# A change to a kernel

A Trainium2 kernel in raw Bass. Each change is traced through the code before it is run; then its result is given, and at the end why.

## The inputs

From the reference program:

~~~python
kernel_name = 'mk_gps_d1_gnn_r32_6d92fe'
~~~

The reference program's inputs, by name, type and shape:

~~~text
x: float32 [625, 1024]
src: int32 [10000]
dst: int32 [10000]
L0_gnn_W: float32 [4, 1024, 256]
L0_gnn_a_l: float32 [4, 256]
L0_gnn_a_r: float32 [4, 256]
L0_mix_w_qkv: float32 [1024, 3072]
L0_mix_w_o: float32 [1024, 1024]
L0_ffn_weight: float32 [1024, 1024]
L0_ffn_bias: float32 [1024]
~~~

## The kernel

This version passes the check below. Parts that the changes do not touch are left out, as marked.

~~~python
import concourse.bass as bass
from concourse import mybir
from contextlib import ExitStack
def gps_layer(nc, x, edges, a_lr, weights, ffn_weights, bias, out):
    f32, f32r, bf16 = mybir.dt.float32, mybir.dt.float32r, mybir.dt.bfloat16
    f16, i16, i32, fp8 = mybir.dt.float16, mybir.dt.int16, mybir.dt.int32, mybir.dt.float8e4
    ALU, ACT = mybir.AluOpType, mybir.ActivationFunctionType
    AX = mybir.AxisListType
    ds = bass.ds
    N, D = x.shape
    P = 125
    NT = N // P
    KT = D // 128
    HEADS, F = 4, 256
    CH = 512
    DK, PAIR = 64, 128
    NPAIR = D // PAIR
    HP = NPAIR // 2
    E = edges.shape[1]
    ET = E // P
    SEG = ET // NT
    QUAD = 4
    HALF = (N + 1) // 2 + 1
    NPAD = 2 * ((N + 1) // 2)
    BASE = 4096
    GROUP_SEGS = [(0, 1), (2, 3), (4,)]
    NG = len(GROUP_SEGS)
    assert max(len(g) for g in GROUP_SEGS) * SEG * P < BASE and NT * P == N and ET * P == E
    MAGIC = 12582912.0
    NEG = -1.0e38
    NEG_FLOOR = -4.0e37
    SLOPE, LN_EPS, DEN_EPS = 0.2, 1e-5, 1e-6
    Z_CH, KV_CH, Q_CH = 2, 4, 2
    RQ = (Z_CH + KV_CH) * KT
    UPS = 2 * NT
    NU = D // CH * KT
    ctx = ExitStack()
    with ctx:
        base = (nc.sbuf_base + 31) // 32 * 32
        AREA = 60480
        RAW, WHI, WLO = 126016, 134208, 142400
        KVO, CNT, MSK, ELB, GAT = 150592, 154752, 161024, 167296, 172320
        PHI, TERN, TMP, FRAW, IOTA, END = 174752, 184992, 193184, 203424, 207520, 208800
        ctx.enter_context(nc.sbuf_tensor("arena", [128, END], mybir.dt.uint8))
        def at(name, shape, dtype, offset):
            return nc.alloc_sbuf_tensor_at(name, shape, dtype, offset=base + offset)
        def sb(name, shape, dtype=f32):
            return ctx.enter_context(nc.sbuf_tensor(name, shape, dtype))
        x_sb = at("x_sb", [P, NT, D], f32, 0)
        act_hi = at("act_hi", [128, KT, N], f32r, 20480)
        act_lo = at("act_lo", [128, KT, N], f32r, 40480)
        z_hi = at("z_hi", [P, NT, D], f32r, AREA)
        z_lo = at("z_lo", [P, NT, D], f32r, AREA + 20480)
        k_sb = at("k_sb", [P, NT, CH], f32, AREA + 40960)
        v_sb = at("v_sb", [P, NT, HP, PAIR + 1], f32, AREA + 51200)
        onehot_dst = at("onehot_dst", [P, SEG, NPAD], bf16, AREA)
        onehot_src = at("onehot_src", [P, SEG, HALF], bf16, AREA + 20032)
        csum = at("csum", [P, NT, HALF], f32, AREA + 32768)
        row_t_sb = at("row_t_sb", [128, 2, 4, P], f32, AREA + 40960)
        alr = at("alr", [P, 2, D], f32, AREA + 48512)
        edge_i = at("edge_i", [P, 2, ET], i32, AREA + 56704)
        half_i = at("half_i", [P, 2, ET], i32, AREA + 57344)
        dst_f = at("dst_f", [P, ET], f32, AREA + 57984)
        src_half = at("src_half", [P, ET], f32, AREA + 58304)
        src_worth = at("src_worth", [P, ET], f32, AREA + 58624)
        wo_hi = at("wo_hi", [128, KT, D], f32r, AREA)
        wo_lo = at("wo_lo", [128, KT, D], f32r, AREA + 32768)
        w_raw = at("w_raw", [128, QUAD, CH], f32, RAW)
        w_hi = at("w_hi", [128, QUAD, CH], f32r, WHI)
# ... lines 70 to 87 left out
        f_raw = at("f_raw", [128, 2, CH], f32, FRAW)
        above = at("above", [128, 2, CH], fp8, IOTA)
        bias_sb = at("bias_sb", [P, D], f32, PHI)
        quant_t = at("quant_t", [128, 2, KT, 128], bf16, PHI + 4096)
        tmp = at("tmp", [P, NT, CH], f32, TMP)
        unpack = at("unpack", [P, NT, HALF], f32, TMP)
        rows = at("rows", [P, 2, D], f32, TMP)
        iota = at("iota", [P, NPAD], f16, IOTA)
        ident = sb("ident", [128, 128])
        ones = sb("ones", [128, 128])
        zeros = sb("zeros", [P, P], f16)
        bn = sb("bn", [P, 2, 6])
        mv = sb("mv", [P, NT, 2])
        ln = sb("ln", [P, NT, 9])
        elr = sb("elr", [P, NT, 2 * HEADS])
        sm = sb("sm", [P, UPS, 6])
        ssum = sb("ssum", [P, UPS])
        rsum = sb("rsum", [P, UPS])
        den = sb("den", [P, 2, 2 * NPAIR])
        amax = sb("amax", [P, NT + 1])
        gmax = sb("gmax", [1, 1])
        abs_sum = sb("abs_sum", [128, NU + 1])
        scales = sb("scales", [128, 8])
        ps = ctx.enter_context(nc.psum_tensor("ps", [128, 8, 512], f32))
        pt_ps = ps[:, 5:7, :].rearrange("p b (c q) -> p (b c) q", q=128)
        AGG = 7
        def sem(name):
            return ctx.enter_context(nc.semaphore(name))
        edges_in, alr_in, bias_in = sem("edges_in"), sem("alr_in"), sem("bias_in")
        row_t_in = sem("row_t_in")
        x_in = [sem(f"x_in{t}") for t in range(NT)]
        raw_in = [sem(f"raw_in{s}") for s in range(QUAD)]
# ... lines 120 to 123 left out
        oh_ready, oh_used = sem("oh_ready"), sem("oh_used")
        count_done = sem("count_done")
        bank_free = sem("bank_free")
        ln_a, ln_std = sem("ln_a"), sem("ln_std")
# ... lines 128 to 149 left out
        wo_done, x1, centred_in = sem("wo_done"), sem("x1"), sem("centred_in")
# ... lines 151 to 154 left out
        LNS = 10
        ELS = 4
        EL0 = 1 + Z_CH * NT * ELS
        QT_STEP = 2 * KT - NT
        TERN_FIRST = 6
        NUNIT = HEADS * NT
        UNIT_STEPS = [5, 6, 7, 9, 10, 11, 12, 13, 14, 15]
        EL_STEP = 3
        def unit(u):
            return u // NT, u % NT
        def stream_q(i):
            return RQ + i if i < QUAD else RQ + QUAD + 2 * (i - QUAD) + 1
        def stream_o(i):
            return RQ + QUAD + 2 * i if i < NU - QUAD else RQ + NU + i
        NSTREAM = RQ + 2 * NU
        EARLY = RQ + QUAD
        block = ctx.enter_context(nc.Block())
        @block.sync
        def _(sp):
            sp.dma_start(edge_i[:], edges.rearrange("a (p t) -> p a t", p=P)).then_inc(edges_in, 16)
            for t in range(NT):
                sp.dma_start(x_sb[:, t, :], x[t * P:(t + 1) * P, :]).then_inc(x_in[t], 16)
                if t < QUAD:
                    sp.dma_start(w_raw[:, t, :], weights[t]).then_inc(raw_in[t], 16)
            sp.dma_start(alr[:], bass.AP(a_lr.tensor, 0, [[0, P], [1, 2 * D]])).then_inc(alr_in, 16)
            def load_quad(q):
                for s in range(QUAD):
                    sp.wait_ge(w_ready, q * QUAD + (s + 1 - QUAD))
                    sp.dma_start(w_raw[:, s, :], weights[ds(q * QUAD + s, 1)].rearrange("a p n -> p (a n)"))\
                      .then_inc(raw_in[s], 16)
            for s in range(2):
                sp.dma_start(f_raw[:, s, :], ffn_weights[s]).then_inc(f_in[s], 16)
            with sp.Fori(1, NU // 2) as h:
                for s in range(2):
                    sp.wait_ge(f_abs, h * 2 + (s - 1))
                    sp.dma_start(f_raw[:, s, :], ffn_weights[ds(h * 2 + s, 1)].rearrange("a p n -> p (a n)"))\
                      .then_inc(f_in[s], 16)
            for s in range(2):
                sp.wait_ge(f_abs, NU + s - 1)
                sp.dma_start(f_raw[:, s, :], ffn_weights[s]).then_inc(f_in[s], 16)
            QA = EARLY // QUAD + 1
            with sp.Fori(1, QA) as q:
                load_quad(q)
            with sp.Fori(QA, NSTREAM // QUAD) as q:
                load_quad(q)
                for s in range(2):
                    u = (q - QA) * 2 + (s + 2)
                    sp.wait_ge(f_tern, u - 1)
                    sp.dma_start(f_raw[:, s, :], ffn_weights[ds(u, 1)].rearrange("a p n -> p (a n)"))\
                      .then_inc(f_in[s], 16)
            for u in range(2 + 2 * (NSTREAM // QUAD - QA), NU):
                sp.wait_ge(f_tern, u - 1)
                sp.dma_start(f_raw[:, u % 2, :], ffn_weights[u]).then_inc(f_in[u % 2], 16)
            sp.wait_ge(qt_done, 2 * NT)
            sp.dma_start(bias_sb[:], bass.AP(bias.tensor, 0, [[0, P], [1, D]])).then_inc(bias_in, 16)
            for t in range(NT):
                for c in range(2):
                    sp.wait_ge(y_ready, 2 * t + c + 1)
                    sp.dma_start(out[t * P:(t + 1) * P, c * CH:(c + 1) * CH],
                                 x_sb[:, t, c * CH:(c + 1) * CH]).then_inc(stored, 16)
            sp.wait_ge(stored, 16 * 2 * NT)
        @block.gpsimd
        def _(pool):
            pool.iota(iota[:], [[1, NPAD]], base=0, channel_multiplier=0,
                      allow_small_or_imprecise_dtypes=True).then_inc(consts, 1)
            pool.memset(zeros[:], 0.0).then_inc(consts, 1)
            pool.memset(ones[:], 1.0).then_inc(consts, 1)
            pool.memset(ident[:], 0.0).then_inc(consts, 1)
            pool.wait_ge(consts, 4)
            pool.affine_select(out=ident[:], in_=ident[:], compare_op=ALU.not_equal, fill=1.0, base=0,
                               pattern=[[-1, 128]], channel_multiplier=1).then_inc(consts, 1)
            pool.memset(kv_blocks[:], 0.0).then_inc(kv_zero, 1)
            def lo_quad(q):
                for s in range(QUAD):
                    pool.wait_ge(w_hi_ready, q * QUAD + (s + 1))
                    pool.tensor_tensor(w_lo[:, s, :], w_raw[:, s, :], w_hi[:, s, :].bitcast(f32),
                                       ALU.subtract).then_inc(w_ready, 1)
            lo_quad(0)
            for t in range(NT):
                for b in range(2):
                    pool.wait_ge(row_t_in, 2 * t + b + 1)
                    sl = (slice(None), slice(4 * b, 4 * b + 4), slice(t * P, (t + 1) * P))
                    pool.tensor_tensor(act_lo[sl], row_t_sb[:, b, :, :], act_hi[sl].bitcast(f32),
                                       ALU.subtract).then_inc(act_ready, 1)
            with pool.Fori(1, EARLY // QUAD) as q:
                lo_quad(q)
            def lo_q(i):
                pool.wait_ge(w_hi_ready, stream_q(i) + 1)
                pool.tensor_tensor(w_lo[:, i % QUAD, :], w_raw[:, stream_q(i) % QUAD, :],
                                   w_hi[:, i % QUAD, :].bitcast(f32), ALU.subtract).then_inc(w_ready, 1)
            def lo_o(i):
                c, k = i // KT, i % KT
                pool.wait_ge(w_hi_ready, stream_o(i) + 1)
                pool.tensor_tensor(wo_lo[:, k, c * CH:(c + 1) * CH], w_raw[:, stream_o(i) % QUAD, :],
                                   wo_hi[:, k, c * CH:(c + 1) * CH].bitcast(f32),
                                   ALU.subtract).then_inc(w_ready, 1)
            for i in range(NU):
                lo_o(i)
                if i + QUAD < NU:
                    lo_q(i + QUAD)
            pool.wait_ge(bias_in, 16)
            for t in range(NT):
                pool.wait_ge(centred_in, t + 1)
                pool.tensor_tensor(x_sb[:, t, :], x_sb[:, t, :], bias_sb[:], ALU.add).then_inc(biased, 1)
        @block.scalar
        def _(act):
            def hi_unit(slot):
                act.activation(w_hi[:, slot, :], w_raw[:, slot, :], ACT.Copy).then_inc(w_hi_ready, 1)
            def row(t):
                act.wait_ge(ln_a, LNS * t + 5)
                act.activation(ln[:, t, 1:2], ln[:, t, 0:1], ACT.Sqrt).then_inc(ln_std, 1)
                if t >= 2:
                    act.wait_ge(row_t, 2 * (t - 1))
                act.activation(rows[:, t % 2, :], x_sb[:, t, :], ACT.Identity, bias=ln[:, t, 7:8]).then_inc(row_mid, 1)
                act.wait_ge(row_mid, t + 1)
                act.wait_ge(ln_a, LNS * (t + 1))
                act.activation(rows[:, t % 2, :], rows[:, t % 2, :], ACT.Identity, scale=ln[:, t, 6:7])\
                   .then_inc(row_ready, 1)
            def split_rows(t):
                for b in range(2):
                    src = pt_ps[:, 4 * b:4 * b + 4, :P]
                    act.wait_ge(row_t, 2 * t + b + 1)
                    act.activation(act_hi[:, 4 * b:4 * b + 4, t * P:(t + 1) * P], src, ACT.Copy)
                    if t >= 1:
                        act.wait_ge(act_ready, 2 * (t - 1) + b + 1)
                    act.activation(row_t_sb[:, b, :, :], src, ACT.Copy).then_inc(row_t_in, 1)
            def copy_counts(g):
                for nt in range(NT):
                    act.wait_ge(count_done, g * NT + nt + 1)
                    act.activation(packed[:, g, nt, :], ps[:P, nt, :HALF], ACT.Copy).then_inc(bank_free, 1)
            def abs_of(us):
                for u in us:
                    act.wait_ge(f_in[u % 2], 16 * (u // 2 + 1))
                    act.activation(f_raw[:, u % 2, :], f_raw[:, u % 2, :], ACT.Abs,
                                   accum_out=abs_sum[:, u:u + 1]).then_inc(f_abs, 1)
            for s in range(QUAD):
                act.wait_ge(raw_in[s], 16)
                hi_unit(s)
            row(0)
            split_rows(0)
            row(1)
            abs_of(range(0, 4))
            copy_counts(0)
            split_rows(1)
            row(2)
            abs_of(range(4, 10))
            split_rows(2)
            row(3)
            row(4)
            abs_of(range(10, NU))
            copy_counts(1)
            split_rows(3)
            split_rows(4)
            copy_counts(2)
            def step_split(ci, k, q):
                s = k % QUAD
                act.wait_ge(raw_in[s], q * 16 + 16)
                if k < KT - 1:
                    act.wait_ge(w_used, ci * (KT - 1) + (k + 1))
                else:
                    act.wait_ge(proj_done, ci * NT + NT)
                hi_unit(s)
            with act.Fori(0, Z_CH) as c:
                for k in range(KT - 1):
                    step_split(c, k, c * 2 + (k // QUAD + 1))
# ... lines 320 to 324 left out
                for nt in range(NT):
                    act.wait_ge(bank_free, (c + NG) * NT + (nt + 1))
                    act.activation(z_hi[:, nt, ds(c * CH, CH)], tmp[:, nt, :], ACT.Copy).then_inc(z_hi_ready, 1)
            def phi(dst, ci, round_, between=None):
                def exp(nt):
                    act.wait_ge(kq_min, round_ * NT + (nt + 1))
                    act.activation(dst[:, nt, :], dst[:, nt, :], ACT.Exp).then_inc(kq_exp, 1)
# ... lines 332 to 340 left out
            def exps_of(u, un):
                b = u % 2
                act.wait_ge(st, un * 6 + 6)
                act.wait_ge(pr, un * 2 + 1)
                act.activation(exp_a[:], score[:, b, :], ACT.Exp, bias=sm[:, u, 2:3]).then_inc(exps, 1)
                act.activation(exp_b[:], score[:, b, :], ACT.Exp, bias=sm[:, u, 3:4], scale=SLOPE).then_inc(exps, 1)
# ... lines 347 to 361 left out
                    def split():
                        ci = j * 2 + (Z_CH + g // KT)
                        step_split(ci, g % KT, ci * 2 + (g % KT // QUAD + 1))
# ... lines 365 to 377 left out
            def hi_at(dst, pos):
                act.wait_ge(raw_in[pos % QUAD], 16 * (pos // QUAD + 1))
                act.activation(dst, w_raw[:, pos % QUAD, :], ACT.Copy).then_inc(w_hi_ready, 1)
            def hi_q(i):
                ci, k = Z_CH + KV_CH + i // KT, i % KT
                if i + QUAD < NU:
                    if k < KT - 1:
                        act.wait_ge(w_used, ci * (KT - 1) + k + 1)
                    else:
                        act.wait_ge(proj_done, ci * NT + NT)
                    hi_at(w_hi[:, i % QUAD, :], stream_q(i + QUAD))
            def copy_q_t(i):
                c, t = i // NT, i % NT
                act.wait_ge(qt_done, i + 1)
                act.activation(q_t[:, HP * c:HP * c + HP, t * P:(t + 1) * P],
                               pt_ps[:, 4 * (i % 2):4 * (i % 2) + 4, :P], ACT.Copy).then_inc(qt_free, 1)
# ... lines 394 to 406 left out
            def second_ln(t):
                act.wait_ge(x1, X1S * t + 7)
                act.activation(centred[:, t, :], x_sb[:, t, :], ACT.Identity, bias=ln[:, t, 7:8]).then_inc(centred_in, 1)
                act.activation(ln[:, t, 1:2], ln[:, t, 0:1], ACT.Sqrt).then_inc(ln_std, 1)
            for t in range(NT):
                for b in range(2):
# ... lines 413 to 417 left out
                    second_ln(t - 1)
            second_ln(NT - 1)
            for t in range(NT):
                for b in range(2):
                    act.wait_ge(quant_ps, 2 * t + b + 1)
                    if t >= 2:
                        act.wait_ge(ffn_done, 2 * (t - 1))
                    act.activation(quant_t[:, t % 2, 4 * b:4 * b + 4, :P],
                                   ps[:, 6 + b, :].rearrange("p (c q) -> p c q", q=128)[:, :, :P],
                                   ACT.Copy, bias=-MAGIC).then_inc(quant_ready, 1)
        @block.vector
        def _(dve):
            def rstd(t, signal, n):
                c = ln[:, t, :]
                dve.reciprocal(c[:, 2:3], c[:, 1:2]).then_inc(signal, 1)
                dve.wait_ge(signal, n + 1)
                dve.tensor_tensor(c[:, 3:4], c[:, 2:3], c[:, 2:3], ALU.mult).then_inc(signal, 1)
                dve.wait_ge(signal, n + 2)
                dve.tensor_tensor(c[:, 4:5], c[:, 3:4], c[:, 0:1], ALU.mult).then_inc(signal, 1)
                dve.wait_ge(signal, n + 3)
                dve.tensor_scalar(c[:, 5:6], c[:, 4:5], -0.5, 1.5, ALU.mult, ALU.add).then_inc(signal, 1)
                dve.wait_ge(signal, n + 4)
                dve.tensor_tensor(c[:, 6:7], c[:, 5:6], c[:, 2:3], ALU.mult).then_inc(signal, 1)
                dve.wait_ge(signal, n + 5)
            dve.wait_ge(edges_in, 16)
            dve.tensor_copy(dst_f[:], edge_i[:, 1, :]).then_inc(idx, 1)
            dve.tensor_scalar(half_i[:, 0, :], edge_i[:, 0, :], 1, None, ALU.arith_shift_right).then_inc(idx, 1)
            dve.tensor_scalar(half_i[:, 1, :], edge_i[:, 0, :], 1, None, ALU.bitwise_and).then_inc(idx, 1)
            dve.wait_ge(idx, 3)
            dve.tensor_copy(src_half[:], half_i[:, 0, :]).then_inc(idx, 1)
            dve.tensor_scalar(src_worth[:], half_i[:, 1, :], float(BASE - 1), 1.0, ALU.mult, ALU.add).then_inc(idx, 1)
            dve.wait_ge(idx, 5)
            dve.wait_ge(consts, 5)
            def onehots(n):
                with dve.Fori(n * SEG // QUAD, (n + 1) * SEG // QUAD) as q:
                    slot = (q - n * SEG // QUAD) * QUAD
                    for s in range(QUAD):
                        dve.wait_ge(oh_used, q * QUAD + (s + 1))
                        dve.tensor_scalar(onehot_dst[:, ds(slot + s, 1), :].rearrange("p a n -> p (a n)"), iota[:], dst_f[:, ds(q * QUAD + s, 1)], None,
                                          ALU.is_equal).then_inc(oh_ready, 1)
                        dve.tensor_scalar(onehot_src[:, ds(slot + s, 1), :].rearrange("p a n -> p (a n)"), iota[:, :HALF], src_half[:, ds(q * QUAD + s, 1)],
                                          src_worth[:, ds(q * QUAD + s, 1)], ALU.is_equal, ALU.mult)\
                           .then_inc(oh_ready, 1)
            def statistics(n):
                dve.wait_ge(x_in[n], 16)
                for h in range(2):
                    dve.bn_stats(bn[:, h, :], x_sb[:, n, h * CH:(h + 1) * CH]).then_inc(ln_a, 1)
                dve.wait_ge(ln_a, LNS * n + 2)
                dve.bn_aggr(mv[:, n, :], bn[:].rearrange("p a b -> p (a b)")).then_inc(ln_a, 1)
                dve.wait_ge(ln_a, LNS * n + 3)
                dve.tensor_scalar(ln[:, n, 0:1], mv[:, n, 1:2], LN_EPS, None, ALU.add).then_inc(ln_a, 1)
                dve.tensor_scalar(ln[:, n, 7:8], mv[:, n, 0:1], -1.0, None, ALU.mult).then_inc(ln_a, 1)
                dve.wait_ge(ln_std, n + 1)
                rstd(n, ln_a, LNS * n + 5)
            for n in range(NT - 1):
                onehots(n)
                statistics(n)
            statistics(NT - 1)
            onehots(NT - 1)
            dve.wait_ge(f_abs, NU)
            dve.reduce_sum(abs_sum[:, NU:NU + 1], abs_sum[:, :NU], axis=AX.X).then_inc(fscale, 1)
            dve.wait_ge(row_t, 2 * NT)
            ups = 0
            dve.wait_ge(bank_free, NG * NT)
            for g in range(NG):
                pk, un, cs = packed[:, g, :, :], unpack[:], csum[:]
                dve.tensor_scalar(un, pk, -BASE / 2.0 + 48.0, 1.0 / BASE, ALU.add, ALU.mult).then_inc(up, 1)
                ups += 1
                dve.wait_ge(up, ups)
                dve.tensor_scalar(un, un, MAGIC, MAGIC, ALU.add, ALU.subtract).then_inc(up, 1)
                ups += 1
                dve.wait_ge(up, ups)
                dve.scalar_tensor_tensor(pk, un, -float(BASE), pk, ALU.mult, ALU.add).then_inc(up, 1)
                if g == 0:
                    dve.tensor_copy(cs, un).then_inc(up, 1)
                elif g < NG - 1:
                    dve.tensor_tensor(cs, cs, un, ALU.add).then_inc(up, 1)
                else:
                    dve.tensor_tensor(counts[:, :, 1:NPAD:2], cs[:, :, :NPAD // 2], un[:, :, :NPAD // 2],
                                      ALU.add).then_inc(up, 1)
                ups += 2
                dve.wait_ge(up, ups)
            for g in range(1, NG - 1):
                dve.tensor_tensor(packed[:, 0, :, :], packed[:, 0, :, :], packed[:, g, :, :], ALU.add).then_inc(up, 1)
                ups += 1
                dve.wait_ge(up, ups)
            dve.tensor_tensor(counts[:, :, 0:NPAD:2], packed[:, 0, :, :NPAD // 2],
                              packed[:, NG - 1, :, :NPAD // 2], ALU.add).then_inc(up, 1)
            ups += 1
            dve.wait_ge(up, ups)
            dve.tensor_scalar(no_edge[:], counts[:], 0.0, NEG, ALU.is_equal, ALU.mult).then_inc(up, 1)
            ups += 1
            dve.wait_ge(up, ups)
# ... lines 511 to 513 left out
            with dve.Fori(0, Z_CH) as c:
                for nt in range(NT):
                    for a in range(2):
                        for side in range(2):
# ... lines 518 to 520 left out
                            dve.scalar_tensor_tensor(
                                out=junk[:], in0=tmp[:, nt, a * F:(a + 1) * F], scalar=1.0,
                                in1=alr[:, side, ds(c * CH + a * F, F)], op0=ALU.mult, op1=ALU.mult,
                                accum_out=elr[:, nt, ds(c * 2 + (side * HEADS + a), 1)]).then_inc(el, 1)
                    dve.wait_ge(el, (c * NT + nt) * ELS + (ELS + 1))
                    dve.wait_ge(z_hi_ready, c * NT + (nt + 1))
                    dve.tensor_tensor(z_lo[:, nt, ds(c * CH, CH)], tmp[:, nt, :],
                                      z_hi[:, nt, ds(c * CH, CH)].bitcast(f32), ALU.subtract).then_inc(z_used, 1)
            dve.wait_ge(z_used, (1 + Z_CH) * NT)
            dve.wait_ge(fs_ps, 1)
            dve.tensor_scalar(scales[:, 0:1], ps[:, 7, 0:1], 1.0 / (D * D), None, ALU.mult).then_inc(fscale, 1)
            dve.wait_ge(fscale, 2)
            dve.tensor_scalar(scales[:, 1:2], scales[:, 0:1], 0.5, None, ALU.mult).then_inc(fscale, 1)
            dve.tensor_scalar(scales[:, 2:3], scales[:, 0:1], -0.5, None, ALU.mult).then_inc(fscale, 1)
            dve.wait_ge(fscale, 4)
            dve.sem_inc(kq_ready, NT)
            dve.memset(v_sb[:, :, :, PAIR:PAIR + 1], 1.0).then_inc(ones_v, 1)
            dve.sem_inc(pr, 1)
            def phi(dst, round_, ci):
                def end(nt):
                    dve.wait_ge(kq_exp, round_ * NT + (nt + 1))
                    dve.scalar_tensor_tensor(dst[:, nt, :], tmp[:, nt, :], 1.0, dst[:, nt, :],
                                             ALU.add, ALU.max).then_inc(kq_ready, 1)
                for nt in range(NT):
                    dve.wait_ge(bank_free, (ci + NG) * NT + (nt + 1))
                    dve.tensor_scalar(dst[:, nt, :], tmp[:, nt, :], 0.0, None, ALU.min).then_inc(kq_min, 1)
                    if nt >= 1:
                        end(nt - 1)
                end(NT - 1)
# ... lines 550 to 568 left out
            def probs(u, j):
                a, dt = unit(u)
                un = j * UPS + u
                dve.wait_ge(exps, un * 2 + 2)
                dve.tensor_tensor(exp_a[:], exp_a[:], exp_b[:], ALU.max).then_inc(pr, 1)
                dve.wait_ge(pr, un * 2 + 2)
                dve.tensor_tensor_reduce(out=prob[:, u % 2, :], in0=exp_a[:], in1=counts[:, dt, :N], scale=1.0,
                                         scalar=0.0, op0=ALU.mult, op1=ALU.add,
                                         accum_out=ssum[:, u:u + 1]).then_inc(pr, 1)
            def take(u, j):
                un = j * UPS + u
                dve.wait_ge(pt_hi_ready, un + 1)
                dve.tensor_tensor(pt_lo[:], pt_ps[:P, 0:NT, :P], pt_hi[:].bitcast(f32),
                                  ALU.subtract).then_inc(pt_ready, 1)
            def add_gat(u, j):
                a, dt = unit(u)
                un = j * UPS + u
                dve.tensor_scalar(rsum[:, u:u + 1], ssum[:, u:u + 1], 1e-30, None, ALU.max).then_inc(rs, 1)
                dve.wait_ge(rs, un * 2 + 1)
                dve.reciprocal(rsum[:, u:u + 1], rsum[:, u:u + 1]).then_inc(rs, 1)
                dve.wait_ge(rs, un * 2 + 2)
                dve.wait_ge(agg_done, un + 2)
                cols = ds(j * 2 * F + a * F, F)
                dve.scalar_tensor_tensor(x_sb[:, dt, cols], ps[:P, AGG, :F], rsum[:, u:u + 1],
                                         x_sb[:, dt, cols], ALU.mult, ALU.add).then_inc(agg_free, 1)
# ... lines 594 to 622 left out
            def ternary(u):
                b, c, k = u % 2, u // KT, u % KT
                dve.wait_ge(f_in[b], 16 * ((NU + u) // 2 + 1))
                if u >= 2:
                    dve.wait_ge(f_tern, u - 1)
                dve.tensor_scalar(above[:, b, :], f_raw[:, b, :], scales[:, 1:2], None, ALU.is_gt,
                                  saturate=False).then_inc(f_above, 1)
                dve.wait_ge(f_above, u + 1)
                dve.scalar_tensor_tensor(tern[:, k, c * CH:(c + 1) * CH], f_raw[:, b, :], scales[:, 2:3],
                                         above[:, b, :], ALU.is_lt, ALU.subtract,
                                         saturate=False).then_inc(f_tern, 1)
            for u in range(TERN_FIRST):
                ternary(u)
# ... lines 636 to 639 left out
            PB = [3, 3, 2]
            def attention(t):
                for b, n in enumerate(PB):
                    dve.wait_ge(num_done, 3 * t + b + 1)
                    src = ps[:P, 5 + b, :n * (PAIR + 2)].rearrange("p (r f) -> p r f", f=PAIR + 2)
                    dve.tensor_scalar(den[:, t % 2, 6 * b:6 * b + 2 * n].rearrange("p (r h) -> p r h", h=2),
                                      src[:, :, PAIR:PAIR + 2], DEN_EPS, None, ALU.add).then_inc(at_v, 1)
                dve.wait_ge(at_v, 4 * t + 3)
                dve.reciprocal(den[:, t % 2, :], den[:, t % 2, :]).then_inc(at_v, 1)
                dve.wait_ge(at_v, 4 * t + 4)
                if t >= 2:
                    dve.wait_ge(attn_t, 2 * (t - 1))
                for b, n in enumerate(PB):
                    for h in range(2):
                        src = ps[:P, 5 + b, :n * (PAIR + 2)].rearrange("p (r f) -> p r f", f=PAIR + 2)
                        dst = rows[:, t % 2, 3 * b * PAIR:(3 * b + n) * PAIR].rearrange("p (r f) -> p r f", f=PAIR)
                        dv = den[:, t % 2, 6 * b:6 * b + 2 * n].rearrange("p (r h) -> p r h", h=2)
                        dve.tensor_tensor(dst[:, :, h * DK:(h + 1) * DK], src[:, :, h * DK:(h + 1) * DK],
                                          dv[:, :, h:h + 1].broadcast_to([P, n, DK]), ALU.mult).then_inc(attn_ready, 1)
            def attn_split(t):
                for b in range(2):
                    dve.wait_ge(attn_hi, 2 * t + b + 1)
                    sl = (slice(None), slice(4 * b, 4 * b + 4), slice(t * P, (t + 1) * P))
                    dve.tensor_tensor(act_lo[sl], ps[:, 4 + b, :].rearrange("p (c q) -> p c q", q=128)[:, :, :P],
                                      act_hi[sl].bitcast(f32), ALU.subtract).then_inc(attn_lo, 1)
            def second_ln(t):
                n = X1S * t
                for c in range(2):
                    dve.wait_ge(wo_done, 2 * t + c + 1)
                    dve.tensor_tensor(x_sb[:, t, c * CH:(c + 1) * CH], ps[:P, 2 * (t % 2) + c, :],
                                      x_sb[:, t, c * CH:(c + 1) * CH], ALU.add).then_inc(x1, 1)
                dve.wait_ge(x1, n + 2)
                for h in range(2):
                    dve.bn_stats(bn[:, h, :], x_sb[:, t, h * CH:(h + 1) * CH]).then_inc(x1, 1)
                dve.wait_ge(x1, n + 4)
                dve.bn_aggr(mv[:, t, :], bn[:].rearrange("p a b -> p (a b)")).then_inc(x1, 1)
                dve.wait_ge(x1, n + 5)
                dve.tensor_scalar(ln[:, t, 0:1], mv[:, t, 1:2], LN_EPS, None, ALU.add).then_inc(x1, 1)
                dve.tensor_scalar(ln[:, t, 7:8], mv[:, t, 0:1], -1.0, None, ALU.mult).then_inc(x1, 1)
                dve.wait_ge(centred_in, t + 1)
                dve.tensor_reduce(ln[:, t, 8:9], centred[:, t, :], axis=AX.X, op=ALU.max,
                                  apply_absolute_value=True).then_inc(x1, 1)
                dve.wait_ge(ln_std, NT + t + 1)
                rstd(t, x1, n + 8)
                dve.tensor_tensor(amax[:, t:t + 1], ln[:, t, 8:9], ln[:, t, 6:7], ALU.mult).then_inc(x1, 1)
            dve.wait_ge(kq_ready, 5 * NT)
            attention(0)
            attn_split(0)
            for t in range(NT):
                if t + 1 < NT:
                    attention(t + 1)
                    attn_split(t + 1)
                second_ln(t)
            dve.wait_ge(x1, X1S * NT)
            dve.reduce_max(amax[:, NT:NT + 1], amax[:, :NT], axis=AX.X).then_inc(gm, 1)
            dve.wait_ge(gm_ps, 1)
            dve.reduce_max(gmax[:], ps[0:1, 4, :P], axis=AX.X).then_inc(gm, 1)
            dve.wait_ge(gm_ps, 2)
            dve.tensor_scalar(scales[:P, 3:4], ps[:P, 5, 0:1], 1.0 / 127.0, None, ALU.mult).then_inc(gm, 1)
            dve.wait_ge(gm, 3)
            dve.reciprocal(scales[:P, 4:5], scales[:P, 3:4]).then_inc(quant, 1)
            dve.scalar_tensor_tensor(scales[:P, 5:6], scales[:P, 3:4], -1.0, scales[:P, 0:1],
                                     ALU.mult, ALU.mult).then_inc(quant, 1)
            dve.wait_ge(quant, 2)
            dve.tensor_scalar(ln[:, :, 5], ln[:, :, 6], scales[:P, 4:5], None, ALU.mult).then_inc(quant, 1)
            dve.wait_ge(quant, 3)
            def quantise(t):
                dve.tensor_scalar(rows[:, t % 2, :], centred[:, t, :], ln[:, t, 5:6], 127.0,
                                  ALU.mult, ALU.min).then_inc(quant, 1)
                dve.wait_ge(quant, 3 + 2 * t + 1)
                dve.tensor_scalar(rows[:, t % 2, :], rows[:, t % 2, :], -128.0, MAGIC, ALU.max, ALU.add).then_inc(quant, 1)
            def finish(t):
                dve.wait_ge(biased, t + 1)
                for c in range(2):
                    dve.wait_ge(ffn_done, 2 * t + c + 1)
                    dve.scalar_tensor_tensor(x_sb[:, t, c * CH:(c + 1) * CH], ps[:P, 2 * (t % 2) + c, :],
                                             scales[:P, 5:6], x_sb[:, t, c * CH:(c + 1) * CH],
                                             ALU.mult, ALU.add).then_inc(y_ready, 1)
            quantise(0)
            quantise(1)
# ... lines 720 to 725 left out
        def _(pe):
            def three_pass(dst, a, b, first, last):
                pe.matmul(dst, a[0], b[0], start=first, stop=False)
                pe.matmul(dst, a[0], b[1], start=False, stop=False)
                return pe.matmul(dst, a[1], b[0], start=False, stop=last)
            def row_transposes(n):
                pe.wait_ge(row_ready, n + 1)
                for b in range(2):
                    if n > 0:
                        pe.wait_ge(row_t_in, 2 * (n - 1) + b + 1)
                    for c in range(4):
                        last = pe.transpose(pt_ps[:, 4 * b + c, :P],
                                            rows[:, n % 2, (4 * b + c) * 128:(4 * b + c + 1) * 128], ident[:P, :P])
                    last.then_inc(row_t, 1)
            def count(n, first, end):
                with pe.Fori(first // QUAD, end // QUAD) as q:
                    slot = (q - n * SEG // QUAD) * QUAD
                    for s in range(QUAD):
                        pe.wait_ge(oh_ready, q * (2 * QUAD) + (2 * s + 2))
                        for nt in range(NT):
                            last = pe.matmul(
                                ps[:P, nt, :HALF],
                                onehot_dst[:, ds(slot + s, 1), nt * P:(nt + 1) * P].rearrange("p a n -> p (a n)"),
                                onehot_src[:, ds(slot + s, 1), :].rearrange("p a n -> p (a n)"),
                                start=False, stop=False)
                        last.then_inc(oh_used, 1)
            pe.sem_inc(oh_used, SEG)
            pe.wait_ge(consts, 5)
            for g, segs in enumerate(GROUP_SEGS):
                for nt in range(NT):
                    if g > 0:
                        pe.wait_ge(bank_free, (g - 1) * NT + nt + 1)
                    pe.matmul(ps[:P, nt, :HALF], zeros[:], iota[:, :HALF], start=True, stop=False)
                for n in segs:
                    if n >= 1:
                        row_transposes(n - 1)
                    first, half, end = (n * SEG + h * SEG // 2 for h in range(3))
                    if n < NT - 1:
                        count(n, first, end)
                    else:
                        count(n, first, half)
                        row_transposes(n)
                        count(n, half, end)
                    if n == segs[-1]:
                        for nt in range(NT):
                            pe.matmul(ps[:P, nt, :HALF], zeros[:], iota[:, :HALF], start=False,
                                      stop=True).then_inc(count_done, 1)
            pe.wait_ge(act_ready, 2 * NT)
            def step(ci, k, unit_no, slot):
                pe.wait_ge(w_ready, unit_no)
                for nt in range(NT):
                    if k == 0:
                        pe.wait_ge(bank_free, (ci + NG - 1) * NT + (nt + 1))
                    rws = slice(nt * P, (nt + 1) * P)
                    last = three_pass(ps[:P, nt, :], (act_hi[:, k, rws], act_lo[:, k, rws]),
                                      (w_hi[:, slot, :], w_lo[:, slot, :]), k == 0, k == KT - 1)
                    if k == KT - 1:
                        last.then_inc(proj_done, 1)
                if k < KT - 1:
                    last.then_inc(w_used, 1)
            with pe.Fori(0, Z_CH) as c:
                for k in range(KT):
# ... lines 788 to 794 left out
            with pe.Fori(0, 2) as j:
                for g in range(2 * KT):
                    u = UNIT_STEPS.index(g) if g in UNIT_STEPS else None
                    if u is not None:
# ... lines 799 to 801 left out
                        for s in range(NT):
                            last = pe.transpose(pt_ps[:P, s, :P], prob[:, u % 2, s * P:(s + 1) * P], ident[:P, :P])
                        last.then_inc(pt_done, 1)
                    ci = j * 2 + (Z_CH + g // KT)
                    step(ci, g % KT, ci * KT + (g % KT + 1), g % QUAD)
                    if g == EL_STEP:
                        for a in range(2):
# ... lines 809 to 813 left out
                            for s in range(NT):
                                last = pe.matmul(pt_ps[:P, s, :P], ones[:P, :P], diag[:, a, s, :], start=True, stop=True)
                            last.then_inc(el_ps, 1)
                    if u is not None:
                        pe.wait_ge(pt_ready, un + 1)
                        pe.wait_ge(agg_free, un + 1)
                        cols = ds(j * 2 * F + a * F, F)
                        for s in range(NT):
                            last = three_pass(ps[:P, AGG, :F], (pt_hi[:, s, :], pt_lo[:, s, :]),
                                              (z_hi[:, s, cols], z_lo[:, s, cols]), s == 0, s == NT - 1)
                        last.then_inc(agg_done, 1)
                pe.wait_ge(bank_free, (j * 2 + (Z_CH + 1 + NG)) * NT + NT)
                pe.wait_ge(kq_ready, j * NT + 2 * NT)
                for b in range(2):
                    for r in range(2):
                        pr_ = 2 * b + r
                        for nt in range(NT):
                            last = pe.matmul(ps[:, 5 + b, r * (PAIR + 1):(r + 1) * (PAIR + 1)],
                                             k_sb[:, nt, pr_ * PAIR:(pr_ + 1) * PAIR], v_sb[:, nt, pr_, :],
                                             start=nt == 0, stop=nt == NT - 1)
                    last.then_inc(kv_done, 1)
            def q_transposes(i):
                pe.wait_ge(kq_ready, 3 * NT + i + 1)
                if i >= 2:
                    pe.wait_ge(qt_free, i - 1)
                for r in range(HP):
                    last = pe.transpose(pt_ps[:, 4 * (i % 2) + r, :P], phi_q[:, i % NT, r * 128:(r + 1) * 128],
                                        ident[:P, :P])
                last.then_inc(qt_done, 1)
            for i in range(NU):
                if i == QT_STEP:
# ... lines 845 to 850 left out
            def numerator(t):
                for r in range(NPAIR):
                    b, i = r // 3, r % 3
                    last = pe.matmul(ps[:P, 5 + b, i * (PAIR + 2):(i + 1) * (PAIR + 2)],
                                     q_t[:, r, t * P:(t + 1) * P], kv_blocks[:, r, :], start=True, stop=True)
                    if i == 2 or r == NPAIR - 1:
                        last.then_inc(num_done, 1)
            def attn_transposes(t):
                for b in range(2):
                    pe.wait_ge(attn_ready, 6 * (t + 1))
                    for c in range(4):
                        last = pe.transpose(ps[:, 4 + b, c * 128:c * 128 + P],
                                            rows[:, t % 2, (4 * b + c) * 128:(4 * b + c + 1) * 128], ident[:P, :P])
                    last.then_inc(attn_t, 1)
# ... lines 865 to 889 left out
            def quant_transposes(t):
                pe.wait_ge(quant, 3 + 2 * (t + 1))
                for b in range(2):
                    if t > 0:
                        pe.wait_ge(quant_ready, 2 * (t - 1) + b + 1)
                    for c in range(4):
                        last = pe.transpose(ps[:, 6 + b, c * 128:c * 128 + P],
                                            rows[:, t % 2, (4 * b + c) * 128:(4 * b + c + 1) * 128], ident[:P, :P])
                    last.then_inc(quant_ps, 1)
# ... lines 899 to 911 left out
def _units(w):
    rows, cols = w.shape
    return w.reshape(rows // 128, 128, cols // 512, 512).transpose(2, 0, 1, 3).reshape(-1, 128, 512)
# ... lines 915 to 921 left out
    first = 4
# ... lines 923 to 927 left out
    weights = np.concatenate([z, k[:h], v[:h], k[h:], v[h:], *mixed])
# ... lines 929 to 934 left out
def kernel(x, src, dst, L0_gnn_W, L0_gnn_a_l, L0_gnn_a_r, L0_mix_w_qkv, L0_mix_w_o, L0_ffn_weight, L0_ffn_bias):
# ... lines 936 to 944 left out
    args = [nc.dram_tensor(k, v.shape, mybir.dt.from_np(v.dtype), kind="ExternalInput").ap()
            for k, v in arrays.items()]
    out = nc.dram_tensor("out_0", x.shape, mybir.dt.float32, kind="ExternalOutput").ap()
# ... lines 948 to 951 left out
~~~

## The check

Each version is built for the chip and then run in the instruction-level simulator with its race detector on. The run must end, and the outputs must be finite and agree with the reference within bounds. A version can fail by a data race, a semaphore race, a deadlock, NaN or inf, wrong values, a read of memory that it has not written, or a refusal by the build. The simulator fills memory that was never written with NaN and refuses most reads of bytes that still belong to an earlier tile.

## Change 1, to the kernel above

~~~diff
--- before.py
+++ after.py
@@ -19,6 +19,8 @@
     E = edges.shape[1]
     ET = E // P
     SEG = ET // NT
+    RING = SEG // 2
+    STATS_AT = [1, 2, 3, 4, 8, 9, 10, 11, 12]
     QUAD = 4
     HALF = (N + 1) // 2 + 1
     NPAD = 2 * ((N + 1) // 2)
@@ -53,8 +55,8 @@
         z_lo = at("z_lo", [P, NT, D], f32r, AREA + 20480)
         k_sb = at("k_sb", [P, NT, CH], f32, AREA + 40960)
         v_sb = at("v_sb", [P, NT, HP, PAIR + 1], f32, AREA + 51200)
-        onehot_dst = at("onehot_dst", [P, SEG, NPAD], bf16, AREA)
-        onehot_src = at("onehot_src", [P, SEG, HALF], bf16, AREA + 20032)
+        onehot_dst = at("onehot_dst", [P, RING, NPAD], bf16, AREA)
+        onehot_src = at("onehot_src", [P, RING, HALF], bf16, AREA + 20032)
         csum = at("csum", [P, NT, HALF], f32, AREA + 32768)
         row_t_sb = at("row_t_sb", [128, 2, 4, P], f32, AREA + 40960)
         alr = at("alr", [P, 2, D], f32, AREA + 48512)
@@ -97,7 +99,7 @@
         ones = sb("ones", [128, 128])
         zeros = sb("zeros", [P, P], f16)
         bn = sb("bn", [P, 2, 6])
-        mv = sb("mv", [P, NT, 2])
+        mv = sb("mv", [P, 2])
         ln = sb("ln", [P, NT, 9])
         elr = sb("elr", [P, NT, 2 * HEADS])
         sm = sb("sm", [P, UPS, 6])
@@ -174,8 +176,8 @@
             sp.dma_start(edge_i[:], edges.rearrange("a (p t) -> p a t", p=P)).then_inc(edges_in, 16)
             for t in range(NT):
                 sp.dma_start(x_sb[:, t, :], x[t * P:(t + 1) * P, :]).then_inc(x_in[t], 16)
-                if t < QUAD:
-                    sp.dma_start(w_raw[:, t, :], weights[t]).then_inc(raw_in[t], 16)
+            for s in range(QUAD):
+                sp.dma_start(w_raw[:, s, :], weights[s]).then_inc(raw_in[s], 16)
             sp.dma_start(alr[:], bass.AP(a_lr.tensor, 0, [[0, P], [1, 2 * D]])).then_inc(alr_in, 16)
             def load_quad(q):
                 for s in range(QUAD):
@@ -287,10 +289,10 @@
                     act.wait_ge(f_in[u % 2], 16 * (u // 2 + 1))
                     act.activation(f_raw[:, u % 2, :], f_raw[:, u % 2, :], ACT.Abs,
                                    accum_out=abs_sum[:, u:u + 1]).then_inc(f_abs, 1)
+            row(0)
             for s in range(QUAD):
                 act.wait_ge(raw_in[s], 16)
                 hi_unit(s)
-            row(0)
             split_rows(0)
             row(1)
             abs_of(range(0, 4))
@@ -300,10 +302,10 @@
             abs_of(range(4, 10))
             split_rows(2)
             row(3)
-            row(4)
             abs_of(range(10, NU))
             copy_counts(1)
             split_rows(3)
+            row(4)
             split_rows(4)
             copy_counts(2)
             def step_split(ci, k, q):
@@ -427,18 +429,19 @@
                                    ACT.Copy, bias=-MAGIC).then_inc(quant_ready, 1)
         @block.vector
         def _(dve):
-            def rstd(t, signal, n):
-                c = ln[:, t, :]
-                dve.reciprocal(c[:, 2:3], c[:, 1:2]).then_inc(signal, 1)
-                dve.wait_ge(signal, n + 1)
-                dve.tensor_tensor(c[:, 3:4], c[:, 2:3], c[:, 2:3], ALU.mult).then_inc(signal, 1)
-                dve.wait_ge(signal, n + 2)
-                dve.tensor_tensor(c[:, 4:5], c[:, 3:4], c[:, 0:1], ALU.mult).then_inc(signal, 1)
-                dve.wait_ge(signal, n + 3)
-                dve.tensor_scalar(c[:, 5:6], c[:, 4:5], -0.5, 1.5, ALU.mult, ALU.add).then_inc(signal, 1)
-                dve.wait_ge(signal, n + 4)
-                dve.tensor_tensor(c[:, 6:7], c[:, 5:6], c[:, 2:3], ALU.mult).then_inc(signal, 1)
-                dve.wait_ge(signal, n + 5)
+            def rstd_step(i, c, signal, n):
+                if i > 0:
+                    dve.wait_ge(signal, n + i)
+                if i == 0:
+                    dve.reciprocal(c[:, 2:3], c[:, 1:2]).then_inc(signal, 1)
+                elif i == 1:
+                    dve.tensor_tensor(c[:, 3:4], c[:, 2:3], c[:, 2:3], ALU.mult).then_inc(signal, 1)
+                elif i == 2:
+                    dve.tensor_tensor(c[:, 4:5], c[:, 3:4], c[:, 0:1], ALU.mult).then_inc(signal, 1)
+                elif i == 3:
+                    dve.tensor_scalar(c[:, 5:6], c[:, 4:5], -0.5, 1.5, ALU.mult, ALU.add).then_inc(signal, 1)
+                else:
+                    dve.tensor_tensor(c[:, 6:7], c[:, 5:6], c[:, 2:3], ALU.mult).then_inc(signal, 1)
             dve.wait_ge(edges_in, 16)
             dve.tensor_copy(dst_f[:], edge_i[:, 1, :]).then_inc(idx, 1)
             dve.tensor_scalar(half_i[:, 0, :], edge_i[:, 0, :], 1, None, ALU.arith_shift_right).then_inc(idx, 1)
@@ -448,32 +451,40 @@
             dve.tensor_scalar(src_worth[:], half_i[:, 1, :], float(BASE - 1), 1.0, ALU.mult, ALU.add).then_inc(idx, 1)
             dve.wait_ge(idx, 5)
             dve.wait_ge(consts, 5)
-            def onehots(n):
-                with dve.Fori(n * SEG // QUAD, (n + 1) * SEG // QUAD) as q:
-                    slot = (q - n * SEG // QUAD) * QUAD
-                    for s in range(QUAD):
-                        dve.wait_ge(oh_used, q * QUAD + (s + 1))
-                        dve.tensor_scalar(onehot_dst[:, ds(slot + s, 1), :].rearrange("p a n -> p (a n)"), iota[:], dst_f[:, ds(q * QUAD + s, 1)], None,
-                                          ALU.is_equal).then_inc(oh_ready, 1)
-                        dve.tensor_scalar(onehot_src[:, ds(slot + s, 1), :].rearrange("p a n -> p (a n)"), iota[:, :HALF], src_half[:, ds(q * QUAD + s, 1)],
-                                          src_worth[:, ds(q * QUAD + s, 1)], ALU.is_equal, ALU.mult)\
-                           .then_inc(oh_ready, 1)
-            def statistics(n):
-                dve.wait_ge(x_in[n], 16)
-                for h in range(2):
-                    dve.bn_stats(bn[:, h, :], x_sb[:, n, h * CH:(h + 1) * CH]).then_inc(ln_a, 1)
-                dve.wait_ge(ln_a, LNS * n + 2)
-                dve.bn_aggr(mv[:, n, :], bn[:].rearrange("p a b -> p (a b)")).then_inc(ln_a, 1)
-                dve.wait_ge(ln_a, LNS * n + 3)
-                dve.tensor_scalar(ln[:, n, 0:1], mv[:, n, 1:2], LN_EPS, None, ALU.add).then_inc(ln_a, 1)
-                dve.tensor_scalar(ln[:, n, 7:8], mv[:, n, 0:1], -1.0, None, ALU.mult).then_inc(ln_a, 1)
-                dve.wait_ge(ln_std, n + 1)
-                rstd(n, ln_a, LNS * n + 5)
-            for n in range(NT - 1):
-                onehots(n)
-                statistics(n)
-            statistics(NT - 1)
-            onehots(NT - 1)
+            def onehots(n, s):
+                dve.wait_ge(oh_used, n * SEG + (s + 1))
+                dve.tensor_scalar(onehot_dst[:, s % RING, :], iota[:], dst_f[:, ds(n * SEG + s, 1)], None,
+                                  ALU.is_equal).then_inc(oh_ready, 1)
+                dve.tensor_scalar(onehot_src[:, s % RING, :], iota[:, :HALF], src_half[:, ds(n * SEG + s, 1)],
+                                  src_worth[:, ds(n * SEG + s, 1)], ALU.is_equal, ALU.mult).then_inc(oh_ready, 1)
+            def statistics(n, step):
+                row = x_sb[:, ds(n, 1), :].rearrange("p a d -> p (a d)")
+                c = ln[:, ds(n, 1), :].rearrange("p a d -> p (a d)")
+                if step < 2:
+                    dve.bn_stats(bn[:, step, :], row[:, step * CH:(step + 1) * CH]).then_inc(ln_a, 1)
+                elif step == 2:
+                    dve.bn_aggr(mv[:], bn[:].rearrange("p a b -> p (a b)")).then_inc(ln_a, 1)
+                elif step == 3:
+                    dve.wait_ge(ln_a, n * LNS + 3)
+                    dve.tensor_scalar(c[:, 0:1], mv[:, 1:2], LN_EPS, None, ALU.add).then_inc(ln_a, 1)
+                    dve.tensor_scalar(c[:, 7:8], mv[:, 0:1], -1.0, None, ALU.mult).then_inc(ln_a, 1)
+                else:
+                    if step == 4:
+                        dve.wait_ge(ln_std, n + 1)
+                    rstd_step(step - 4, c, ln_a, n * LNS + 5)
+            def segment(n, arrived):
+                for s in range(SEG):
+                    if s == STATS_AT[2]:
+                        dve.wait_ge(ln_a, n * LNS + 2)
+                    onehots(n, s)
+                    if s in STATS_AT:
+                        if s == STATS_AT[0]:
+                            for t in arrived:
+                                dve.wait_ge(x_in[t], 16)
+                        statistics(n, STATS_AT.index(s))
+            segment(0, [0])
+            with dve.Fori(1, NT) as n:
+                segment(n, range(1, NT))
             dve.wait_ge(f_abs, NU)
             dve.reduce_sum(abs_sum[:, NU:NU + 1], abs_sum[:, :NU], axis=AX.X).then_inc(fscale, 1)
             dve.wait_ge(row_t, 2 * NT)
@@ -672,15 +683,17 @@
                 for h in range(2):
                     dve.bn_stats(bn[:, h, :], x_sb[:, t, h * CH:(h + 1) * CH]).then_inc(x1, 1)
                 dve.wait_ge(x1, n + 4)
-                dve.bn_aggr(mv[:, t, :], bn[:].rearrange("p a b -> p (a b)")).then_inc(x1, 1)
+                dve.bn_aggr(mv[:], bn[:].rearrange("p a b -> p (a b)")).then_inc(x1, 1)
                 dve.wait_ge(x1, n + 5)
-                dve.tensor_scalar(ln[:, t, 0:1], mv[:, t, 1:2], LN_EPS, None, ALU.add).then_inc(x1, 1)
-                dve.tensor_scalar(ln[:, t, 7:8], mv[:, t, 0:1], -1.0, None, ALU.mult).then_inc(x1, 1)
+                dve.tensor_scalar(ln[:, t, 0:1], mv[:, 1:2], LN_EPS, None, ALU.add).then_inc(x1, 1)
+                dve.tensor_scalar(ln[:, t, 7:8], mv[:, 0:1], -1.0, None, ALU.mult).then_inc(x1, 1)
                 dve.wait_ge(centred_in, t + 1)
                 dve.tensor_reduce(ln[:, t, 8:9], centred[:, t, :], axis=AX.X, op=ALU.max,
                                   apply_absolute_value=True).then_inc(x1, 1)
                 dve.wait_ge(ln_std, NT + t + 1)
-                rstd(t, x1, n + 8)
+                for i in range(5):
+                    rstd_step(i, ln[:, t, :], x1, n + 8)
+                dve.wait_ge(x1, n + 13)
                 dve.tensor_tensor(amax[:, t:t + 1], ln[:, t, 8:9], ln[:, t, 6:7], ALU.mult).then_inc(x1, 1)
             dve.wait_ge(kq_ready, 5 * NT)
             attention(0)
@@ -737,19 +750,15 @@
                         last = pe.transpose(pt_ps[:, 4 * b + c, :P],
                                             rows[:, n % 2, (4 * b + c) * 128:(4 * b + c + 1) * 128], ident[:P, :P])
                     last.then_inc(row_t, 1)
-            def count(n, first, end):
-                with pe.Fori(first // QUAD, end // QUAD) as q:
-                    slot = (q - n * SEG // QUAD) * QUAD
-                    for s in range(QUAD):
-                        pe.wait_ge(oh_ready, q * (2 * QUAD) + (2 * s + 2))
+            def count(half, end):
+                with pe.Fori(half, end) as q:
+                    for s in range(RING):
+                        pe.wait_ge(oh_ready, q * (2 * RING) + (2 * s + 2))
                         for nt in range(NT):
-                            last = pe.matmul(
-                                ps[:P, nt, :HALF],
-                                onehot_dst[:, ds(slot + s, 1), nt * P:(nt + 1) * P].rearrange("p a n -> p (a n)"),
-                                onehot_src[:, ds(slot + s, 1), :].rearrange("p a n -> p (a n)"),
-                                start=False, stop=False)
+                            last = pe.matmul(ps[:P, nt, :HALF], onehot_dst[:, s, nt * P:(nt + 1) * P],
+                                             onehot_src[:, s, :], start=False, stop=False)
                         last.then_inc(oh_used, 1)
-            pe.sem_inc(oh_used, SEG)
+            pe.sem_inc(oh_used, RING)
             pe.wait_ge(consts, 5)
             for g, segs in enumerate(GROUP_SEGS):
                 for nt in range(NT):
@@ -759,13 +768,12 @@
                 for n in segs:
                     if n >= 1:
                         row_transposes(n - 1)
-                    first, half, end = (n * SEG + h * SEG // 2 for h in range(3))
                     if n < NT - 1:
-                        count(n, first, end)
+                        count(2 * n, 2 * n + 2)
                     else:
-                        count(n, first, half)
+                        count(2 * n, 2 * n + 1)
                         row_transposes(n)
-                        count(n, half, end)
+                        count(2 * n + 1, 2 * n + 2)
                     if n == segs[-1]:
                         for nt in range(NT):
                             pe.matmul(ps[:P, nt, :HALF], zeros[:], iota[:, :HALF], start=False,
~~~

### Trace

1. Hunks in order.
 - Constants `RING = SEG // 2` and `STATS_AT` are added.
 - `onehot_dst` and `onehot_src` shrink from SEG to RING slots at the same offsets.
 - `mv` loses its NT dimension.
 - SP: the four `w_raw` loads follow all five x loads.
 - ACT: `row(0)` precedes the `hi_unit` calls; `row(4)` moves behind `split_rows(3)`.
 - DVE: `rstd` becomes `rstd_step`; one-hots and statistics interleave in `segment`, with segments 1 to 4 in a `Fori`.
 - `second_ln` uses the single `mv` and calls `rstd_step` five times.
 - PE: `count` loops over half segments, and `oh_used` starts at RING.

2. Sizes. `x_sb` takes 20480 bytes = NT*D*4, and GROUP_SEGS names five segments, so NT=5, N=625, D=1024, KT=8, NU=16. NPAD=626 and HALF=314. `onehot_dst` filled 20032 bytes = SEG*1252, so SEG=16 and RING=8. The new rings take 10016 bytes at AREA and 5024 bytes at AREA+20032. Both lie inside their old ranges, so no new overlap arises.

3. Can DVE overwrite a ring slot that PE still reads? Let unit U = 16n+s. DVE waits `oh_used, n * SEG + (s + 1)` = U+1, and PE seeds the semaphore with 8. The wait therefore means U-7 units were consumed, which includes U-8, the slot's previous holder (s % 8 equals U % 8, as 16 is a multiple of 8). U=0..7 need 1..8 and pass on the seed. U=8 needs 9, that is unit 0 consumed. U=79 needs 80, that is 72 consumed. The increment is on the last of five matmuls, and the Trainium skill's tensor engine page states that matmuls start and complete in program order. No overwrite.

4. Does PE read the right unit? `oh_ready, q * (2 * RING) + (2 * s + 2)`: for q=0, s=0 this is 2; for q=9, s=7 it is 160 = 2*80. Unit q*8+s is the (q*8+s+1)th pair, so 2(U+1) matches. `count(2 * n, 2 * n + 2)` covers 16 units; segment 4 is split as 8..9 and 9..10. The slot is `s`, equal to U % 8. The final `oh_used` is 88 instead of 96, and no printed later wait uses it.

5. Statistics, count per segment: two `bn_stats`, one `bn_aggr`, two `tensor_scalar`, five rstd steps, making ten = LNS. `STATS_AT` has nine places for steps 0 to 8, the two `tensor_scalar` sharing step 3. Is `bn` complete before `bn_aggr`? At s=3, `dve.wait_ge(ln_a, n * LNS + 2)` comes before `onehots(n, 3)` and hence before step 2. At s=4, `n * LNS + 3` covers `mv`. Step 4 at s=8 waits `ln_std` n+1, which ACT posts after `ln_a` 10n+5. rstd steps 1 to 4 wait for 10n+6, +7, +8 and +9, each naming the producer of the operand read. Every same-engine read after write has its wait.

6. The old closing `dve.wait_ge(signal, n + 5)` is gone. Who reads `ln[..., 6:7]`? ACT's last activation in `row` waits `ln_a, LNS * (t + 1)` = 10n+10. Could the next segment's `bn_stats` raise that count before the last multiply lands? Both are DVE instructions, which the skill calls strict FIFO with a drain between operations. In addition the next `bn_stats` is at s=1, after several one-hot pairs. Those run through s=13, 14, 15, 0 and 1. The count meets 10n+10 only with the multiply done.

7. Single `mv` and `bn`: may the next segment overwrite what is being read? `bn_aggr(n)` is known complete by the 10n+3 wait. The two readers of `mv` are complete by the 10n+6 wait in rstd step 1. The next writers come later on the same queue. In `second_ln`, `x1` n+5 precedes the reads; n+9 in `rstd_step` follows the readers (positions 6 and 7). The next `bn_aggr` comes after that. The added `dve.wait_ge(x1, n + 13)` restores the wait before `amax`: 2+2+1+2+1+5 = 13. This agrees.

8. x arrival. Segment 0 waits `x_in[0]` at s=1. The loop waits `x_in[1..4]` each trip, all at 16, which stay met. ACT reads `x_sb[:, t]` only after `ln_a` 10t+5, behind those waits. The w_raw loads keep their own semaphores.

9. Deadlock, first trips. DVE passes s=0..7 of segment 0 on the seed, reaching `ln_a` 5 at s=4. ACT `row(0)` then posts `ln_std` 1. PE counts units 0..7 with no row dependency, so s=8..15 go through and `row_ready` becomes 1. ACT then does `hi_unit`; pool's `lo_quad(0)` waits only on that. PE at n=1 runs `row_transposes(0)`; `split_rows(0)` follows, then `row(1)` at `ln_a` 15, reached at s=4 of segment 1. PE's count of 16..31 needs DVE step 4, whose `ln_std` 2 comes from `row(1)`. `copy_counts(0)` is after that. Open.

10. Middle trips. Segment 2: PE waits `bank_free` from `copy_counts(0)`, then transposes row 1, then counts. DVE at s=8 wants `ln_std` 3 from `row(2)`, which follows `split_rows(1)`, which needs the transposes already issued before the count. Segment 3: `split_rows(2)` needs `row_transposes(2)`, which PE issues before counting 48..63. `row(3)` then posts `ln_std` 4, so the count and `copy_counts(1)` finish. `abs_of` in between waits only on SP loads gated by `f_abs`.

11. Last trip, with `row(4)` now after `copy_counts(1)` and `split_rows(3)`. PE group 2 gets its banks, then `row_transposes(3)` (`row_ready` 4, `row_t_in` up to 6 from `split_rows(2)`). `split_rows(3)` gets `row_t` 7 and 8, and its `act_ready` up to 6 comes from pool after `split_rows(2)`. DVE at s=8 needs `oh_used` 73, that is unit 64 consumed; `count(8, 9)` needs only s=0..7, whose steps 0 to 3 ask nothing of ACT beyond row 3. `row(4)` sees `ln_a` 45 and `row_t` 6, and posts `ln_std` 5. s=9..15 need at most 72 consumed, exactly what `count(8, 9)` gives. `ln_a` reaches 50 at s=12, `row_ready` 5 follows, then `row_transposes(4)` and `count(9, 10)`. No cycle.

12. Buffer `rows`: `row(4)` writes slot 0 after `row_t` 6, when transposes of row 2 are done; unchanged in substance. `unpack`, sharing TMP, still waits `row_t` 10.

13. Operands: `c[:, i:i+1]` and `row[...]` use a dynamic middle slice with `rearrange`, the form used earlier for the one-hots, with at most three dynamic operands per instruction, as before. All are SBUF fp32 starting at partition 0. `Fori(8, 9)` makes one trip; the Trainium skill does not say anything against it, and nothing printed depends on more.

14. Weighing: no fault was found. The riskiest new access is the DVE write into a half-size ring; `dve.wait_ge(oh_used, n * SEG + (s + 1))` with `pe.sem_inc(oh_used, RING)` closes it. The remaining doubt lies in how the builder takes the dynamic slices and in the omitted lines. The forecast is a pass.

Verdict before the run: it passes the check (chance of passing: 88 in 100).

### Result

The version passed the check.

## Why change 1 passed

A near version deadlocked:

~~~text
DeadlockException: Deadlock detected!
simulate(): machine quiescent with 31 timeline(s) still parked — deadlock:
  core 0 I-312: parked on SemWait { wait: SyncWait { sync_type: semaphore, id: 103, ant_name: Some("row_t_in"), wait_mode: sem_ge_imm, wait_value: Some(7), wait_reg: None }, receive_overhead_ns: 35 }
  core 0 I-3498: parked on SemWait { wait: SyncWait { sync_type: semaphore, id: 121, ant_name: Some("bank_free"), wait_mode: sem_ge_imm, wait_value: Some(6), wait_reg: None }, receive_overhead_ns: 29 }
[cut]
~~~

From that version to this one (the hunks that bear on the fault; 4 others are left out):

~~~diff
--- before.py
+++ after.py
@@ -303,8 +303,8 @@
             split_rows(2)
             row(3)
-            row(4)
             abs_of(range(10, NU))
             copy_counts(1)
             split_rows(3)
+            row(4)
             split_rows(4)
             copy_counts(2)
~~~

The tightest place is `row(4)` on ACT. Its last activation waits `ln_a, LNS * (t + 1)` = 50, and DVE reaches 50 only at s=12 of segment 4. At s=8 the one-hots need `oh_used` 73, so unit 64 must be counted. That unit is in group 2, whose first PE instruction waits `bank_free` 6, the first increment of `copy_counts(1)`. So `copy_counts(1)` must precede `row(4)` on ACT, as it does here; then `count(2 * n, 2 * n + 1)` with n=4 frees the ring up to s=15.

The near version put `row(4)` before `copy_counts(1)`. ACT waited for `ln_a` 50, DVE for `oh_used` 73, PE for `bank_free` 6. The message fits: I-3498 wants `bank_free` 6, likely PE at g=2, nt=0, and I-312 wants `row_t_in` 7, likely Pool at t=3, starved of `split_rows(3)`. The ACT and DVE waits are not among the message lines shown; they follow from the code. The four other hunks are not printed; in the code above, the place of `row(4)` alone makes or removes this cycle.

The earlier kernel had the early `row(4)` too, but ran `statistics(NT - 1)` before `onehots(NT - 1)`, so 50 needed no segment 4 counting. The rule comes from the code: in-order queues plus these waits.

On a chip. No chip run of this version is shown, and a pass in the simulator leaves that open.

The trace in hindsight. Step 11 decided it: it carried `row(4)` behind `copy_counts(1)`, found `oh_used` 73 and 72 units consumed, and closed the loop. The recount agrees: 64 units from segments 0 to 3 plus 8 from the half count make 72, and the seed of 8 gives 80, what s=15 needs. 

Step 14 ranks the half-size ring as the riskiest write; the near run shows the ring's effect on ACT order to be the tight point. Step 13 leaned on builder behaviour for dynamic slices and the one-trip `Fori`; the result settles both for the build and the simulator.

To carry over. When a ring is shortened and other work is interleaved with its refills, follow each signal that now comes late in a segment to its waiter, and check that the waiter does not stand ahead, on its own queue, of the release that lets that segment's consumer start.
